# A change to a kernel

A Trainium2 kernel in raw Bass. Each change is traced through the code before it is run; then its result is given, and at the end why.

## The inputs

From the reference program:

~~~python
kernel_name = 'mk_flamingo_gated_d2_seqx_r8_cdb7c4'
~~~

The reference program's inputs, by name, type and shape:

~~~text
x: float32 [64, 128, 128]
ctx_1024: float32 [64, 120, 128]
mask_BxS2_if1: int32 [64, 120]
g_xattn: float32 [2]
g_ffn: float32 [2]
L0_xattn_ln_gamma: float32 [128]
L0_xattn_ln_beta: float32 [128]
L0_xattn_W_in: float32 [128, 1024]
L0_xattn_W_out: float32 [1024, 128]
L0_xattn_b_out: float32 [128]
L0_ffn_Wg_s: float32 [256, 128]
L0_ffn_Wu_s: float32 [256, 128]
L0_ffn_Wd_s: float32 [128, 256]
L0_ffn_Wg: float32 [8, 256, 128]
L0_ffn_Wu: float32 [8, 256, 128]
L0_ffn_Wd: float32 [8, 128, 256]
L0_ffn_Wr: float32 [8, 128]
L0_ffn_rb: float32 [8]
L1_xattn_Wq: float32 [128, 1024]
L1_xattn_bq: float32 [1024]
L1_xattn_Wk: float32 [128, 1024]
L1_xattn_bk: float32 [1024]
L1_xattn_Wv: float32 [128, 1024]
L1_xattn_bv: float32 [1024]
L1_xattn_Wo: float32 [1024, 128]
L1_xattn_bo: float32 [128]
L1_ffn_gate_w: float32 [8, 128]
L1_ffn_correction_bias: float32 [8]
L1_ffn_Wg: float32 [8, 128, 64]
L1_ffn_Wu: float32 [8, 128, 64]
L1_ffn_Wd: float32 [8, 64, 128]
L1_ffn_Wg_s: float32 [128, 64]
L1_ffn_Wu_s: float32 [128, 64]
L1_ffn_Wd_s: float32 [64, 128]
~~~

## The kernel

This version passes the check below. Parts that the changes do not touch are left out, as marked.

~~~python
from contextlib import ExitStack
import concourse.bass as bass
from concourse import mybir
F32 = mybir.dt.float32
I32 = mybir.dt.int32
ALU = mybir.AluOpType
ACT = mybir.ActivationFunctionType
AX_X = mybir.AxisListType.X
B, S, D = 64, 128, 128
SC = 120
H, DH = 16, 64
HD = H * DH
MT = HD // 128
NB = 4
G = B // NB
T = NB * S
TC = NB * SC
E = 8
I0 = 256
U0 = E + 1
U1 = E // 2 + 1
# ... lines 22 to 24 left out
NORM2_MIN = 1e-19
MASKED = -1e30
ROUTE_SCALE = 2.5
HB = 4
# ... lines 29 to 41 stand in the diff
    "F0": LN1 | {"xn2": NB, "route": 7, "gate": 1, "craw_in": 16, "mask_in": 16},
# ... lines 43 to 54 stand in the diff
    return sum(RAISED[s].get(sem, 0) for s, _ in stages)
class At:
    def __init__(self, section, index, t):
        self.section, self.index, self.t = section, index, t
    def stage(self):
# ... lines 60 to 65 stand in the diff
        if self.section is LOOP:
            each = raised(LOOP, sem)
            n = raised(FIRST, sem) + raised(LOOP[: self.index], sem) + k
            return self.t * each + n if each else n
        return raised(FIRST, sem) + TRIPS * raised(LOOP, sem) + raised(LAST[: self.index], sem) + k
def run_stages(eng, programs):
    for n, (stage, d) in enumerate(FIRST):
        programs.get(stage, nothing)(d, At(FIRST, n, 0))
    with eng.Fori(0, TRIPS) as t:
        for n, (stage, d) in enumerate(LOOP):
            programs.get(stage, nothing)(t + d, At(LOOP, n, t))
    for n, (stage, d) in enumerate(LAST):
        programs.get(stage, nothing)(TRIPS + d, At(LAST, n, 0))
def nothing(g, at):
    pass
def s_job(n):
# ... lines 82 to 87 stand in the diff
def ot_job(k):
    return 2 + 2 * MT + min(2 * k + AV_LAG - T_LAG + 1, BLK) + k
def u0_job(u, half):
    return half if u == 0 else 2 + 3 * (u - 1) + half
def y0_job(u):
    return 3 * u + 4 if u < U0 - 1 else 3 * u + 2
def u1_job(u):
    return (0, 1)[u] if u < 2 else 3 * u - 3
def y1_job(u, part=0):
    if u == 0:
        return 2
    return (3 * u + 1 if u < U1 - 1 else 3 * u) + part
def flamingo_kernel(nc, x, ctx_in, mask, g_xattn, g_ffn, ln_gamma, ln_beta, w_in, w_out, b_out,
                    w0g, w0u, w0d, w0r, r0b, wq, bq, wk, bk, wv, bv, wo, bo,
                    w1r, c1b, w1g, w1u, w1d, w1gs, w1us, w1ds, out, scratch):
    with ExitStack() as ctx:
        def sb(name, shape, dt=F32):
            return ctx.enter_context(nc.sbuf_tensor(name, shape, dt))
        def sem(name):
            return ctx.enter_context(nc.semaphore(name))
# ... lines 108 to 113 left out
        w0g_sb = sb("w0g_sb", [128, U0, I0])
# ... lines 115 to 119 left out
        w0r_sb = sb("w0r_sb", [128, E])
        w1r_sb = sb("w1r_sb", [128, E])
# ... lines 122 to 132 left out
        ident = sb("ident", [128, 128])
        causal = sb("causal", [128, SC])
        halves = sb("halves", [128, 2])
        before = sb("before", [128, E, E])
# ... lines 137 to 152 left out
        xn = {k: sb(f"xn_{k}", [128, NB, D]) for k in ("L0A", "F0", "L1", "F1")}
        xT = sb("xT", [128, T])
        xTf = sb("xTf", [128, T])
        xT3 = sb("xT3", [128, T])
        cT = sb("cT", [128, NB, SC])
        qT = sb("qT", [128, MT, T])
        kz = sb("kz", [128, NB, MT, 2, SC])
        v_sb = sb("v_sb", [SC, NB, HD])
        qsq = sb("qsq", [128, 2, T])
# ... lines 162 to 180 left out
        vsq = sb("vsq", [SC, HD])
        sg = oT[:].rearrange("p a b q -> p a (b q)")
        lgt = sb("lgt", [128, NB, E])
        gth = sb("gth", [128, NB, E])
        lgt1 = sb("lgt1", [128, NB, E])
        gth1 = sb("gth1", [128, NB, E])
# ... lines 187 to 200 left out
        PA = ctx.enter_context(nc.psum_tensor("PA", [128, A_BANKS, 512], F32))
        PD = ctx.enter_context(nc.psum_tensor("PD", [128, D_BANKS, 512], F32))
        PM = ctx.enter_context(nc.psum_tensor("PM", [128, 512], F32))
        w_attn0 = sem("w_attn0")
        w_small = sem("w_small")
        w_ffn0 = sem("w_ffn0")
        w_attn1 = sem("w_attn1")
        w_ffn1 = sem("w_ffn1")
        const = sem("const")
        gated = sem("gated")
        scaled = sem("scaled")
        bvb = sem("bvb")
        bias1_full = sem("bias1_full")
        a_full, a_done = sem("a_full"), sem("a_done")
        d_full, d_done = sem("d_full"), sem("d_done")
        m_full, m_done = sem("m_full"), sem("m_done")
        x_loaded, c_loaded = sem("x_loaded"), sem("c_loaded")
# ... lines 218 to 224 stand in the diff
        zadd, vs_ready, tanh_ready = sem("zadd"), sem("vs_ready"), sem("tanh_ready")
        res = sem("res")
        mask_ready = sem("mask_ready")
        rmax, exp_ready, rsum, pnorm = sem("rmax"), sem("exp_ready"), sem("rsum"), sem("pnorm")
        route, gate_ready, route1, gate1_ready = sem("route"), sem("gate_ready"), sem("route1"), sem("gate1_ready")
        added = sem("added")
        out_written = sem("out_written")
# ... lines 232 to 235 left out
        SMALL = [(gamma_sb[:], ln_gamma.rearrange("(p a) -> p a", a=1)), (beta_sb[:], ln_beta.rearrange("(p a) -> p a", a=1)),
# ... lines 237 to 242 left out
                 (bq_sb[:], bq), (bk_sb[:], bk), (bv_sb[:], bv), (w0r_sb[:], w0r), (w1r_sb[:], w1r)]
# ... lines 244 to 247 left out
        def _(sp):
            for dst, src in SMALL:
                sp.dma_start(dst, src).then_inc(w_small, 16)
            def s_n(g, at):
# ... lines 252 to 259 left out
            def s_l0a(g, at):
# ... lines 261 to 266 left out
                if at.section is FIRST and at.index > 1:
# ... lines 268 to 272 left out
                    sp.dma_start(w1u_sb[:, U1 - 1, 0:64], w1us).then_inc(w_ffn1, 16)
                    for p in range(2):
                        sp.dma_start(w1d_sb[64 * p:64 * p + 64, 0:U1 - 1, p, :], w1d[p]).then_inc(w_ffn1, 16)
                    sp.dma_start(w1d_sb[0:64, U1 - 1, 0, :], w1ds).then_inc(w_ffn1, 16)
            def s_q(g, at):
                sp.wait_ge(d_done, at("d_done", 1))
                sp.dma_start(scratch[g], qrowT[:]).then_inc(scr_written, 16)
                sp.wait_ge(scr_written, at("scr", 16))
                for n in range(RING):
                    load_logs(g, n)
            def s_l0b(g, at):
                for k in range(2 * NB):
                    if k >= 2:
                        sp.wait_ge(d_done, at("d_done", av_job(k - 2) + 1))
                    rows = scratch[g, NB * H + k * 8:NB * H + k * 8 + 8, :].rearrange("(m r) q -> r m q", r=2)
                    for p in range(2):
                        sp.dma_start(ab[64 * p:64 * p + 64, k % 2, :, :],
                                     rows[p].unsqueeze(0).broadcast_to([64, NB, S])).then_inc(ab_loaded[k % 2], 16)
                    for n in (2 * k + RING, 2 * k + RING + 1):
                        if n < BLK:
                            sp.wait_ge(d_done, at("d_done", s_job(n - RING) + 1))
                            load_logs(g, n)
            def s_f0(g, at):
                if at.section is not FIRST:
                    sp.wait_ge(mask_ready, at("mask"))
                    sp.wait_ge(a_done, at("a_done"))
                sp.dma_start(c_raw[:], c_g[g]).then_inc(craw_loaded, 16)
                sp.dma_start(mask_in[:], mask_g[g].rearrange("(a n) -> a n", a=1).broadcast_to([128, TC])).then_inc(mask_loaded, 16)
# ... lines 301 to 307 stand in the diff
        @block.gpsimd
        def _(pool):
            for tile, value in ((ident, 0.0), (causal, 0.0), (halves, 0.0), (before, 1.0), (before4, 1.0),
                                (eps4, LN_EPS), (minus_half, -0.5), (w1d_sb, 0.0), (n2, 1.0)):
                pool.memset(tile[:], value).then_inc(const, 1)
            pool.memset(kz[:], 0.0).then_inc(const, 1)
            pool.wait_ge(const, 10)
            pool.affine_select(out=ident[:], in_=ident[:], compare_op=ALU.not_equal, fill=1.0, base=0,
# ... lines 316 to 323 left out
            pool.affine_select(out=before[:], in_=before[:], compare_op=ALU.is_ge, fill=0.0, base=-1,
# ... lines 325 to 328 left out
            def rstd_of(at, k, n, src, dst, parts=128):
                pool.tensor_tensor(rst[0:parts, dst, :], src, eps4[0:parts, :], ALU.add).then_inc(rstd, 1)
                pool.wait_ge(rstd, at("rstd", k + 1))
                pool.tensor_tensor(rst[0:parts, dst, :], rst[0:parts, dst, :], minus_half[0:parts, :], ALU.pow).then_inc(rstd, 1)
            def p_n(g, at):
# ... lines 334 to 345 left out
            def p_ln(at, slot):
                pool.wait_ge(aggr, at("aggr", NB))
                rstd_of(at, 0, 2, mv[:, (slot - 3) * NB:(slot - 2) * NB, 1], slot)
            def p_l0a(g, at):
# ... lines 350 to 363 stand in the diff
                    pool.wait_ge(zq_loaded[n % RING], at("zq_in", 16 * (n // RING + 1)))
                    blk = er[0:SC, n % RING, :].rearrange("p (h q) -> p h q", h=HB)
                    pool.tensor_tensor(blk, blk, zk[:, n * HB:(n + 1) * HB].unsqueeze(2).broadcast_to([SC, HB, S]),
                                       ALU.add).then_inc(zadd, 1)
                p_ln(at, 5)
            def p_l1(g, at):
                for n in range(BLK):
                    blk = er[:, n % RING, 0:HB * SC].rearrange("p (h k) -> p h k", h=HB)
                    pool.wait_ge(rsum, at("rsum", n + 1))
                    pool.tensor_tensor(blk, blk, rrc[:, n % RING, :].unsqueeze(2).broadcast_to([128, HB, SC]),
# ... lines 374 to 388 stand in the diff
                nc.scalar.activation(cT[:], bank(at, 1)[:, 0:TC].rearrange("p (b k) -> p b k", b=NB), ACT.Identity,
                                     bias=beta_sb[:, 0:1], scale=gamma_sb[:, 0:1]).then_inc(a_done, 1)
                def square(b):
                    act.wait_ge(d_done, at("d_done", 2 * b + 2))
                    if b >= 1:
                        act.wait_ge(kn2_ready, at("kn2", b))
                    nc.scalar.activation(vsq[:], v_sb[:, b, :], ACT.Square).then_inc(vsq_ready, 1)
                for m in range(MT):
                    nc.scalar.activation(qT[:, m, :], bank(at, 2 + m), ACT.Copy).then_inc(a_done, 1)
# ... lines 398 to 408 stand in the diff
                nc.scalar.activation(rn0[:], lg2[:], ACT.Exp, scale=-0.5).then_inc(logs, 1)
            def a_l0b(g, at):
                for n in range(BLK):
                    act.wait_ge(zadd, at("zadd", n + 1))
                    nc.scalar.activation(er[0:SC, n % RING, :], er[0:SC, n % RING, :], ACT.Tanh).then_inc(tanh_ready, 1)
            def a_l1(g, at):
                act.wait_ge(w_small, N_SMALL)
                nc.scalar.activation(xT[:], bank(at, 0), ACT.Copy).then_inc(a_done, 1)
                nc.scalar.activation(cT[:], bank(at, 1)[:, 0:TC].rearrange("p (b k) -> p b k", b=NB),
                                     ACT.Copy).then_inc(a_done, 1)
                for m in range(MT):
                    nc.scalar.activation(qT[:, m, :], bank(at, 2 + 2 * m), ACT.Identity,
                                         bias=bq_sb[:, m:m + 1]).then_inc(a_done, 1)
                    src = bank(at, 3 + 2 * m)[:, 0:TC].rearrange("p (b k) -> p b k", b=NB)
                    nc.scalar.activation(kz[0:64, :, m, 0, :], src[0:64], ACT.Identity, bias=bk_sb[0:64, m:m + 1])
                    nc.scalar.activation(kz[64:128, :, m, 1, :], src[64:128], ACT.Identity,
                                         bias=bk_sb[64:128, m:m + 1]).then_inc(a_done, 1)
                for s in range(BLK + AV_LAG):
                    if 1 <= s <= BLK:
                        n = s - 1
                        act.wait_ge(rmax, at("rmax", 2 * n + 2))
                        for i in range(HB):
                            row = er[:, n % RING, i * SC:(i + 1) * SC]
                            last = nc.scalar.activation(row, row, ACT.Exp, bias=nmx[:, n % RING, i:i + 1], scale=DH ** -0.5,
                                                        accum_out=rsm[:, n % RING, i:i + 1])
                        last.then_inc(exp_ready, 1)
                    if T_LAG <= s < BLK + T_LAG:
                        n = s - T_LAG
                        nc.scalar.activation(pT[:, n % RING, :, :], bank(at, t_job(n))[0:SC, :].rearrange(
                            "p (h q) -> p h q", h=HB), ACT.Copy).then_inc(a_done, 1)
                    if s >= AV_LAG and (s - AV_LAG) % 2 == 0:
                        k = (s - AV_LAG) // 2
                        nc.scalar.activation(oT[:, k % 2, :, :], bank(at, ot_job(k)).rearrange("p (m q) -> p m q", m=NB),
# ... lines 442 to 464 stand in the diff
            dve.wait_ge(gated, 1)
            dve.wait_ge(w_attn0, 32)
            nc.vector.tensor_scalar(wout_sb[:], wout_sb[:], gates[:, 0:1], 0.5, ALU.mult, ALU.mult).then_inc(scaled, 1)
            nc.vector.tensor_scalar(bias0_sb[:], bias0_sb[:], gates[:, 0:1], None, ALU.mult).then_inc(scaled, 1)
            nc.vector.tensor_scalar(bias1_sb[:], bias1_sb[:], gates[:, 1:2], None, ALU.mult).then_inc(scaled, 1)
            def scale_ffn0():
                dve.wait_ge(w_ffn0, 48)
                nc.vector.tensor_scalar(w0d_sb[:], w0d_sb[:], gates[:, 2:3], None, ALU.mult).then_inc(scaled, 1)
            def scale_rest():
                dve.wait_ge(w_attn1, 64)
                nc.vector.tensor_scalar(wo_sb[:], wo_sb[:], gates[:, 1:2], None, ALU.mult).then_inc(scaled, 1)
                for m in range(MT):
                    nc.vector.tensor_copy(oT[:].rearrange("p a b q -> p (a b) q")[:, m, :],
                                          bv_sb[:, m:m + 1].broadcast_to([128, 128])).then_inc(bvb, 1)
                dve.wait_ge(w_ffn1, 16 * 7)
                nc.vector.tensor_scalar(w1d_sb[:], w1d_sb[:], gates[:, 3:4], None, ALU.mult).then_inc(scaled, 1)
                dve.wait_ge(bias1_full, 1)
# ... lines 482 to 488 stand in the diff
                dve.wait_ge(stat, at("stat", k + NB))
                nc.vector.tensor_copy(held[0:parts, :], stats[0:parts, slot, 0:1])
                for b in range(NB):
                    nc.vector.bn_aggr(mv[0:parts, slot + b, :], stats[0:parts, slot + b, :]).then_inc(aggr, 1)
            def normalise(src, dst, slot, r, parts, ready):
                for b in range(NB):
# ... lines 495 to 500 stand in the diff
                row_stats(at, NB, c_in, NB, SC)
                if at.index:
                    finish_norm(at.before(), x1, xn["F0"], 5, xn1_ready)
                dve.wait_ge(rstd, at("rstd", 7))
                normalise(x_in, xn["L0A"], 0, 3, 128, xn0_ready)
                dve.wait_ge(rstd, at("rstd", 9))
                normalise(c_in, c_in, NB, 4, SC, xn0_ready)
            def v_l0a(g, at):
                def key_norms(b):
                    dve.wait_ge(vsq_ready, at("vsq", b + 1))
                    nc.vector.tensor_reduce(nw[0:SC, 1, b * H:(b + 1) * H],
                                            vsq[:].rearrange("p (h d) -> p h d", h=H), AX_X, ALU.add).then_inc(kn2_ready, 1)
                for j in range(2 * NB):
                    b, half = j // 2, j % 2
                    nc.vector.tensor_copy(v_sb[:, b, half * 512:half * 512 + 512], bank(at, j)[0:SC, :]).then_inc(d_done, 1)
                    if j >= 4 and j % 2 == 0:
                        key_norms((j - 4) // 2)
                    if j == 1 and at.before().stage() == "L1":
# ... lines 519 to 521 left out
                dve.wait_ge(kn2_ready, at("kn2", NB))
                nc.vector.tensor_scalar(n2[0:SC, 1, :], nw[0:SC, 1, :], NORM2_MIN, None, ALU.max).then_inc(nrm, 1)
                dve.wait_ge(m_full, at("m_full", 1))
                nc.vector.tensor_scalar(n2[:, 0, :], PM[:, 0:NB * H], NORM2_MIN, None, ALU.max).then_inc(m_done, 1)
                dve.wait_ge(m_done, at("m_done", 1))
                nc.vector.tensor_scalar(nw[:], n2[:], -0.5, None, ALU.mult).then_inc(nrm, 1)
# ... lines 528 to 546 left out
            def v_l0b(g, at):
# ... lines 548 to 563 left out
            def v_l1(g, at):
                for j in range(2 * NB):
                    b, half = j // 2, j % 2
# ... lines 567 to 618 left out
            def router1(at):
                dve.wait_ge(gate1_ready, at("gate1", 1))
                nc.vector.tensor_scalar(prob1[:], gth1[:], 0.5, 0.5, ALU.mult, ALU.add).then_inc(route1, 1)
# ... lines 622 to 634 left out
            def router1_experts(at):
                ranks(route1, "route1", at, 10, choice, before, E, cmp_a[:], cmp_b[:])
# ... lines 637 to 641 left out
                dve.wait_ge(route1, at("route1", 18))
                nc.vector.reciprocal(wsum[:], wrec[:]).then_inc(route1, 1)
                dve.wait_ge(route1, at("route1", 19))
                nc.vector.tensor_tensor(cw1[:], wsel[:], wsum[:].unsqueeze(2).broadcast_to([128, NB, E]),
# ... lines 646 to 660 stand in the diff
                        router0(at)
                    if u in (3, 4, 5) and at.before().stage() == "R1":
                        (router1, router1_groups, router1_experts)[u - 3](at.before())
                    if u >= 1:
                        y = bank(at, y0_job(u - 1)).rearrange("p (b d) -> p b d", b=NB)
                        if u == 1:
                            nc.vector.tensor_tensor(x2[:], y, x1[:], ALU.add).then_inc(d_done, 1)
                        else:
                            e = u - 2
                            dve.wait_ge(d_done, at("d_done", y0_job(e) + 1))
# ... lines 671 to 673 left out
                            add.then_inc(d_done, 1)
                dve.wait_ge(d_done, at("d_done", D_JOBS["F0"]))
                row_stats(at, 0, x2, 4 * NB, 128)
                if at.section is LAST:
# ... lines 678 to 690 stand in the diff
                        parts = 64 if u == 0 else 128
                        dve.wait_ge(a_done, at("a_done", 1 + u))
                        nc.vector.tensor_tensor(hid[0:parts, u % 2, 0, :], bank(at, u1_job(u))[0:parts, :],
                                                sg[0:parts, u % 2, :], ALU.mult).then_inc(d_done, 1)
                    if u == 1:
                        if at.before().stage() == "R1":
                            router1(at.before())
                            router1_groups(at.before())
                            router1_experts(at.before())
                        y = bank(at, y1_job(0)).rearrange("p (b d) -> p b d", b=NB)
                        store_taken(g, at)
                        nc.vector.tensor_tensor(y_out[:], y, x3[:], ALU.add).then_inc(d_done, 1)
                    if u >= 2:
                        for part in range(2):
                            dve.wait_ge(d_done, at("d_done", y1_job(u - 2, part if u > 2 else 0) + 1))
                            y = bank(at, y1_job(u - 1, part)).rearrange("p (b e d) -> p b e d", b=2, e=2)
                            for r in range(2):
                                e = 2 * (u - 2) + r
                                for b in range(2):
                                    tile = y_out[:, 2 * part + b, :]
                                    step = nc.vector.scalar_tensor_tensor(tile, y[:, b, r, :], cw1[:, 2 * part + b, e:e + 1],
                                                                          tile, ALU.mult, ALU.add)
                                    last = r == 1 and b == 1
                                    step.then_inc(d_done if last else added, 1)
                                if r == 0:
# ... lines 716 to 738 stand in the diff
                return PM
            def turn_tiles(at, k, src, parts, width):
                dst = a_bank(at, k)
                for b in range(NB):
                    last = pe.transpose(dst[:, b * width:b * width + width], src[:, b, :], ident[0:parts, 0:parts])
                last.then_inc(a_full, 1)
            def head_norms(at, m):
                if m == 0:
                    m_bank(at)
                pe.wait_ge(qsq_ready, at("qsq", m + 1))
# ... lines 749 to 756 stand in the diff
                          start=True, stop=True).then_inc(d_full, 1)
            def t_l0a(g, at):
                if at.section is FIRST and at.index == 1:
                    pe.wait_ge(const, N_CONST)
                    pe.wait_ge(w_attn0, 32)
                pe.wait_ge(xn0_ready, at("xn0", -NB))
                turn_tiles(at, 0, xn["L0A"], 128, S)
                pe.wait_ge(xn0_ready, at("xn0"))
                turn_tiles(at, 1, c_in, SC, SC)
                for m in range(MT):
                    pe.matmul(a_bank(at, 2 + m, 1), win_sb[:, m * 128:(m + 1) * 128], xT[:], start=True, stop=True).then_inc(a_full, 1)
                    pe.wait_ge(a_done, at("a_done", 2))
# ... lines 769 to 788 stand in the diff
                    for m in range(MT):
                        last = pe.matmul(PM[:, 0:D], oT[:].rearrange("p a b q -> p (a b) q")[:, m, :], wo_sb[:, m, :],
                                         start=(m == 0), stop=(m == MT - 1))
                    last.then_inc(bias1_full, 1)
                    pe.wait_ge(scaled, 7)
                    pe.wait_ge(w_small, N_SMALL)
            def attention_out(dst, k):
                b = k // 2
                for i in range(8):
                    h = 8 * (k % 2) + i
                    last = pe.matmul(dst[64 * (i % 2):64 * (i % 2) + 64, (i // 2) * S:(i // 2 + 1) * S],
                                     v_sb[:, b, h * DH:(h + 1) * DH], pT[:, (2 * k + i // 4) % RING, i % 4, :],
                                     start=True, stop=True)
                return last
            def project_out(k, weights):
                b, half = k // 2, k % 2
                for i in range(4):
                    last = pe.matmul(PM[:, b * D:(b + 1) * D], oT[:, k % 2, i, :], weights[:, 4 * half + i, :],
                                     start=(half == 0 and i == 0), stop=(half == 1 and i == 3))
                return last
            def t_l0b(g, at):
                pe.wait_ge(scaled, 3)
                for s in range(BLK + 6):
                    if s < BLK:
                        b = s * HB // H
                        if s == 0:
                            pe.wait_ge(a_done, at("a_done"))
                        dst = d_bank(at, s_job(s))
                        for i in range(HB):
                            h = (s * HB + i) % H
                            last = pe.matmul(dst[0:SC, i * S:(i + 1) * S], kz[:, b, h // 2, h % 2, :],
                                             qT[:, h // 2, b * S:(b + 1) * S], start=True, stop=True)
                        last.then_inc(d_full, 1)
                    if s >= 5 and s % 2 == 1 and (s - 5) // 2 < 2 * NB:
# ... lines 823 to 826 left out
                        last = project_out(k, wout_sb)
                        if k == 2 * NB - 1:
                            last.then_inc(m_full, 1)
                    if s >= 3 and s % 2 == 1 and (s - 3) // 2 < 2 * NB:
                        k = (s - 3) // 2
                        pe.wait_ge(vs_ready, at("vs", 0))
                        dst = d_bank(at, av_job(k), s_job(2 * k + 1) + 1)
                        attention_out(dst, k).then_inc(d_full, 1)
            def t_l1(g, at):
                pe.wait_ge(craw_loaded, at("craw_in"))
                pe.wait_ge(xn2_ready, at("xn2"))
                turn_tiles(at, 0, xn["L1"], 128, S)
# ... lines 839 to 845 left out
                for s in range(BLK + AV_LAG + 2):
                    if s < BLK:
                        b = s * HB // H
                        if s == 0:
                            pe.wait_ge(a_done, at("a_done", 2 + 2 * MT))
                        dst = d_bank(at, 2 * NB + s)
                        for i in range(2):
                            t = (s * HB + 2 * i) % H // 2
                            last = pe.matmul(dst[:, i * 2 * SC:(i + 1) * 2 * SC], qT[:, t, b * S:(b + 1) * S],
                                             kz[:, b, t, :, :].rearrange("p r k -> p (r k)"), start=True, stop=True)
                        last.then_inc(d_full, 1)
                    if T_LAG <= s < BLK + T_LAG:
                        n = s - T_LAG
                        dst = a_bank(at, t_job(n))
                        pe.wait_ge(pnorm, at("pnorm", n + 1))
                        for i in range(HB):
                            last = pe.transpose(dst[0:SC, i * S:(i + 1) * S], er[:, n % RING, i * SC:(i + 1) * SC], ident[:])
                        last.then_inc(a_full, 1)
                    if s >= AV_LAG + 2 and s % 2 == 0 and (s - AV_LAG - 2) // 2 < 2 * NB:
                        k = (s - AV_LAG - 2) // 2
                        if k == 0:
                            m_bank(at)
                        pe.wait_ge(a_done, at("a_done", ot_job(k) + 1))
                        last = project_out(k, wo_sb)
                        if k == 2 * NB - 1:
                            last.then_inc(m_full, 1)
                    if s >= AV_LAG and s % 2 == 0 and (s - AV_LAG) // 2 < 2 * NB:
# ... lines 873 to 897 stand in the diff
                        for b in range(NB):
                            for half in range(2):
                                last = pe.matmul(dst[:, b * D:(b + 1) * D], hid[:, (u - 1) % 2, half, b * S:(b + 1) * S],
                                                 w0d_sb[:, w, half, :], start=(half == 0), stop=(half == 1))
                        last.then_inc(d_full, 1)
# ... lines 903 to 910 stand in the diff
                        w, rows = (U1 - 1, 64) if u == 0 else (u - 1, 128)
                        pe.matmul(a_bank(at, u)[0:rows, :], w1g_sb[:, w, 0:rows], xT3[:], start=True, stop=True).then_inc(a_full, 1)
                        pe.matmul(d_bank(at, u1_job(u))[0:rows, :], w1u_sb[:, w, 0:rows], xT3[:], start=True, stop=True).then_inc(d_full, 1)
                    if u == 1:
                        dst = d_bank(at, y1_job(0), u1_job(0) + 1)
                        for b in range(NB):
                            last = pe.matmul(dst[:, b * D:(b + 1) * D], hid[0:64, 0, 0, b * S:(b + 1) * S],
                                             w1d_sb[0:64, U1 - 1, 0, :], start=True, stop=True)
                        last.then_inc(d_full, 1)
                    if u >= 2:
                        for part in range(2):
                            dst = d_bank(at, y1_job(u - 1, part), u1_job(u - 1) + 1)
                            for i in range(2):
                                b = 2 * part + i
# ... lines 925 to 931 stand in the diff
    from concourse import mybir as _mybir
    from concourse.bass_utils import run_bass_kernel_spmd as _run
    w = {k: _np.asarray(v) for k, v in inputs.items()}
    def rows(a):
        return a.reshape(MT, 128, -1).transpose(1, 0, 2)
# ... lines 937 to 940 left out
    arrays = {
# ... lines 942 to 945 left out
        "w0d": _np.concatenate([w["L0_ffn_Wd"], w["L0_ffn_Wd_s"][None]]).reshape(U0, D, 2, 128).transpose(3, 0, 2, 1),
        "w0r": w["L0_ffn_Wr"].T, "r0b": w["L0_ffn_rb"],
        "wq": w["L1_xattn_Wq"], "bq": w["L1_xattn_bq"].reshape(MT, 128).T,
        "wk": w["L1_xattn_Wk"], "bk": w["L1_xattn_bk"].reshape(MT, 128).T,
# ... lines 950 to 964 left out
~~~

## The check

Each version is built for the chip and then run in the instruction-level simulator with its race detector on. The run must end, and the outputs must be finite and agree with the reference within bounds. A version can fail by a data race, a semaphore race, a deadlock, NaN or inf, wrong values, a read of memory that it has not written, or a refusal by the build. The simulator fills memory that was never written with NaN and refuses most reads of bytes that still belong to an earlier tile.

## Change 1, to the kernel above

~~~diff
--- before.py
+++ after.py
@@ -29,13 +29,16 @@
 BLK = NB * H // HB
 A_BANKS, D_BANKS = 4, 3
 RING = 4
-A_JOBS = {"L0A": 2 + MT + 2 * NB, "L1": 2 + 2 * MT + BLK + 2 * NB, "R1": 1, "F0": 1 + 2 * U0, "F1": U1}
-D_JOBS = {"L0A": 2 * NB, "Q": 1, "L0B": BLK + 2 * NB, "L1": 2 * NB + BLK, "F0": 2 * U0 + U0, "F1": U1 + 2 * (U1 - 1) + 1}
-M_JOBS = {"L0A": 1, "L0B": 1, "L1": 1, "R1": 1, "F0": 1}
+A_JOBS = {"L0A": 2 + MT, "KT": 2 * NB, "L1": 2 + 2 * MT + BLK + 2 * NB, "R1": 1, "F0": 1 + 2 * U0,
+          "F0K": 1 + 2 * U0 + 2 * NB, "F1": U1}
+D_JOBS = {"L0A": 2 * NB, "Q": 1, "L0B": BLK + 2 * NB, "L1": 2 * NB + BLK, "R1": 1, "F0": 2 * U0 + U0,
+          "F0K": 2 * U0 + U0, "F1": U1 + 2 * (U1 - 1) + 1}
+M_JOBS = {"L0A": 1, "L0B": 1, "L1": 1, "F0": 1, "F0K": 1}
 LN1 = {"stat": NB, "aggr": NB, "rstd": 2}
 RAISED = {
     "N": {"stat": 2 * NB, "aggr": 2 * NB, "rstd": 9, "xn0": 2 * NB, "x_in": 16, "c_in": 16},
-    "L0A": {"vsq": NB, "kn2": NB, "qsq": MT, "nrm": 8, "logs": 2, "vs": NB},
+    "L0A": {"vsq": NB, "kn2": NB, "qsq": MT, "qsq_used": MT - 1, "nrm": 8, "logs": 2},
+    "KT": {"vs": NB},
     "Q": {"scr": 16},
     "L0B": LN1 | {"xn1": NB, "zadd": BLK, "tanh": BLK, "res": 1, "zq_in": 16 * BLK // RING, "ab_in": 32 * NB},
     "L1": LN1 | {"xn3": NB, "mask": 2, "rmax": 2 * BLK, "exp": BLK, "rsum": BLK, "pnorm": BLK, "res": 1},
@@ -43,12 +46,13 @@
     "R1": {"gate1": 1, "route1": 20},
     "F1": {"out": 16, "added": 3 * 2 * (U1 - 1)},
 }
+RAISED["F0K"] = RAISED["F0"] | RAISED["KT"]
 for _s in RAISED:
     RAISED[_s] = RAISED[_s] | {"a_full": A_JOBS.get(_s, 0), "a_done": A_JOBS.get(_s, 0),
                                "d_full": D_JOBS.get(_s, 0), "d_done": D_JOBS.get(_s, 0),
                                "m_full": M_JOBS.get(_s, 0), "m_done": M_JOBS.get(_s, 0)}
-FIRST = [("N", 0), ("L0A", 0), ("Q", 0), ("L0B", 0), ("N", 1), ("L0A", 1), ("F0", 0), ("Q", 1)]
-LOOP = [("L0B", 1), ("N", 2), ("L1", 0), ("L0A", 2), ("R1", 0), ("F0", 1), ("Q", 2), ("F1", 0)]
+FIRST = [("N", 0), ("L0A", 0), ("KT", 0), ("Q", 0), ("L0B", 0), ("N", 1), ("L0A", 1), ("F0K", 0), ("Q", 1)]
+LOOP = [("L0B", 1), ("N", 2), ("L1", 0), ("L0A", 2), ("R1", 0), ("F0K", 1), ("Q", 2), ("F1", 0)]
 LAST = [("L0B", 1), ("L1", 0), ("R1", 0), ("F0", 1), ("F1", 0), ("L1", 1), ("R1", 1), ("F1", 1)]
 TRIPS = G - 2
 def raised(stages, sem):
@@ -60,6 +64,12 @@
         return self.section[self.index][0]
     def before(self):
         return At(self.section, self.index - 1, self.t)
+    def latest(self, stage):
+        return At(self.section, max(n for n in range(self.index) if self.section[n][0] == stage), self.t)
+    def bank(self, done, banks, k):
+        return (raised(self.section[:self.index], done) + k) % banks
+    def freed(self, done, banks, k):
+        return max(k - banks + 1, -raised(self.section[:self.index], done))
     def __call__(self, sem, k=0):
         if self.section is FIRST:
             return raised(FIRST[: self.index], sem) + k
@@ -82,6 +92,10 @@
     return n + sum(1 for k in range(2 * NB) if 2 * k + 3 < n)
 def av_job(k):
     return min(2 * k + 4, BLK) + k
+def g0_job(with_kt, u, half=0):
+    return 1 + 2 * u + half + (min(u, 2 * NB) if with_kt else 0)
+def kt_job(j):
+    return 3 * j + 3
 T_LAG, AV_LAG = 4, 6
 def t_job(n):
     return 2 + 2 * MT + n + sum(1 for k in range(2 * NB) if 2 * k + 1 + AV_LAG - 1 < n + T_LAG)
@@ -218,7 +232,8 @@
         craw_loaded, mask_loaded = sem("craw_loaded"), sem("mask_loaded")
         stat, aggr, rstd = sem("stat"), sem("aggr"), sem("rstd")
         xn0_ready, xn1_ready, xn2_ready, xn3_ready = sem("xn0_ready"), sem("xn1_ready"), sem("xn2_ready"), sem("xn3_ready")
-        vsq_ready, kn2_ready, qsq_ready = sem("vsq_ready"), sem("kn2_ready"), sem("qsq_ready")
+        vsq_ready, kn2_ready = sem("vsq_ready"), sem("kn2_ready")
+        qsq_ready, qsq_used = sem("qsq_ready"), sem("qsq_used")
         nrm, logs, scr_written = sem("nrm"), sem("logs"), sem("scr_written")
         zq_loaded = [sem(f"zq_loaded{i}") for i in range(RING)]
         ab_loaded = [sem(f"ab_loaded{i}") for i in range(2)]
@@ -301,7 +316,7 @@
             def s_f1(g, at):
                 sp.wait_ge(d_done, at("d_done", D_JOBS["F1"]))
                 sp.dma_start(out_g[g], y_out[:]).then_inc(out_written, 16)
-            run_stages(sp, {"N": s_n, "L0A": s_l0a, "Q": s_q, "L0B": s_l0b, "F0": s_f0, "F1": s_f1})
+            run_stages(sp, {"N": s_n, "L0A": s_l0a, "Q": s_q, "L0B": s_l0b, "F0": s_f0, "F0K": s_f0, "F1": s_f1})
             sp.wait_ge(out_written, 16 * G)
             sp.wait_ge(scr_written, 16 * G)
         N_CONST = 16
@@ -350,14 +365,17 @@
                 for m in range(MT):
                     pool.wait_ge(a_done, at("a_done", 2 + m + 1))
                     if m >= 2:
-                        pool.wait_ge(a_full, at("a_full", 2 + m + 2))
+                        pool.wait_ge(qsq_used, at("qsq_used", m - 1))
                     pool.tensor_tensor(qsq[:, m % 2, :], qT[:, m, :], qT[:, m, :], ALU.mult).then_inc(qsq_ready, 1)
-                pool.wait_ge(nrm, at("nrm", 7))
-                pool.wait_ge(a_done, at("a_done", A_JOBS["L0A"]))
+            def scale_values(at, job_of):
+                pool.wait_ge(nrm, at("nrm"))
                 for b in range(NB):
+                    pool.wait_ge(a_full, at("a_full", job_of(2 * b + 1) + 1))
                     val = v_sb[:, b, :].rearrange("p (h d) -> p h d", h=H)
                     pool.tensor_tensor(val, val, rkh[:, b * H:(b + 1) * H].unsqueeze(2).broadcast_to([SC, H, DH]),
                                        ALU.mult).then_inc(vs_ready, 1)
+            def p_kt(g, at):
+                scale_values(at, lambda j: j)
             def p_l0b(g, at):
                 pool.wait_ge(nrm, at("nrm"))
                 for n in range(BLK):
@@ -374,15 +392,17 @@
                                        ALU.mult).then_inc(pnorm, 1)
                 p_ln(at, 6)
             def p_f0(g, at):
+                if at.stage() == "F0K":
+                    scale_values(at, kt_job)
                 p_ln(at, 7)
-            run_stages(pool, {"N": p_n, "L0A": p_l0a, "L0B": p_l0b, "L1": p_l1, "F0": p_f0})
+            run_stages(pool, {"N": p_n, "L0A": p_l0a, "KT": p_kt, "L0B": p_l0b, "L1": p_l1, "F0": p_f0, "F0K": p_f0})
         @block.scalar
         def _(act):
             act.wait_ge(w_small, N_SMALL)
             nc.scalar.activation(gates[:], gates_in[:], ACT.Tanh).then_inc(gated, 1)
             def bank(at, k):
                 act.wait_ge(a_full, at("a_full", k + 1))
-                return PA[:, k % A_BANKS, :]
+                return PA[:, at.bank("a_done", A_BANKS, k), :]
             def a_l0a(g, at):
                 nc.scalar.activation(xT[:], bank(at, 0), ACT.Identity, bias=beta_sb[:, 0:1],
                                      scale=gamma_sb[:, 0:1]).then_inc(a_done, 1)
@@ -398,11 +418,16 @@
                     if m >= 3 and m % 2 == 1:
                         square((m - 3) // 2)
                 square(NB - 1)
+            def keys(at, job, j):
+                b, t0 = j // 2, 4 * (j % 2)
+                src = bank(at, job)[:, 0:4 * SC].rearrange("p (t k) -> p t k", t=4)
+                nc.scalar.activation(kz[0:64, b, t0:t0 + 4, 0, :], src[0:64], ACT.Copy)
+                nc.scalar.activation(kz[64:128, b, t0:t0 + 4, 1, :], src[64:128], ACT.Copy).then_inc(a_done, 1)
+            def a_kt(g, at):
+                log_norms(at.latest("L0A"))
                 for j in range(2 * NB):
-                    b, t0 = j // 2, 4 * (j % 2)
-                    src = bank(at, 2 + MT + j)[:, 0:4 * SC].rearrange("p (t k) -> p t k", t=4)
-                    nc.scalar.activation(kz[0:64, b, t0:t0 + 4, 0, :], src[0:64], ACT.Copy)
-                    nc.scalar.activation(kz[64:128, b, t0:t0 + 4, 1, :], src[64:128], ACT.Copy).then_inc(a_done, 1)
+                    keys(at, j, j)
+            def log_norms(at):
                 act.wait_ge(nrm, at("nrm", 2))
                 nc.scalar.activation(lg2[:], n2[:], ACT.Ln).then_inc(logs, 1)
                 act.wait_ge(logs, at("logs", 1))
@@ -442,23 +467,32 @@
                                              ACT.Copy).then_inc(a_done, 1)
             def a_f0(g, at):
                 nc.scalar.activation(xTf[:], bank(at, 0), ACT.Copy).then_inc(a_done, 1)
+                with_kt = at.stage() == "F0K"
+                if with_kt:
+                    log_norms(at.latest("L0A"))
+                if at.before().stage() == "R1":
+                    act.wait_ge(d_done, at.before()("d_done", 1))
+                    nc.scalar.activation(gth1[:], lgt1[:], ACT.Tanh, scale=0.5).then_inc(gate1_ready, 1)
                 act.wait_ge(m_done, at("m_done", 1))
                 nc.scalar.activation(gth[:], lgt[:], ACT.Tanh, scale=0.5).then_inc(gate_ready, 1)
                 for j in range(2 * U0):
                     if j >= 2:
                         act.wait_ge(d_done, at("d_done", u0_job((j - 2) // 2, j % 2) + 1))
-                    nc.scalar.activation(sg[:, j % 2, :], bank(at, 1 + j), ACT.Silu).then_inc(a_done, 1)
+                    nc.scalar.activation(sg[:, j % 2, :], bank(at, g0_job(with_kt, j // 2, j % 2)), ACT.Silu).then_inc(a_done, 1)
+                    if with_kt and j % 2 == 1 and j // 2 < 2 * NB:
+                        keys(at, kt_job(j // 2), j // 2)
             def a_r1(g, at):
                 nc.scalar.activation(xT3[:], bank(at, 0), ACT.Copy).then_inc(a_done, 1)
-                act.wait_ge(m_done, at("m_done", 1))
-                nc.scalar.activation(gth1[:], lgt1[:], ACT.Tanh, scale=0.5).then_inc(gate1_ready, 1)
             def a_f1(g, at):
+                if at.before().stage() == "R1":
+                    act.wait_ge(d_done, at.before()("d_done", 1))
+                    nc.scalar.activation(gth1[:], lgt1[:], ACT.Tanh, scale=0.5).then_inc(gate1_ready, 1)
                 for j in range(U1):
                     if j >= 2:
                         act.wait_ge(d_done, at("d_done", u1_job(j - 2) + 1))
                     parts = 64 if j == 0 else 128
                     nc.scalar.activation(sg[0:parts, j % 2, :], bank(at, j)[0:parts, :], ACT.Silu).then_inc(a_done, 1)
-            run_stages(act, {"L0A": a_l0a, "L0B": a_l0b, "L1": a_l1, "R1": a_r1, "F0": a_f0, "F1": a_f1})
+            run_stages(act, {"L0A": a_l0a, "KT": a_kt, "F0K": a_f0, "L0B": a_l0b, "L1": a_l1, "R1": a_r1, "F0": a_f0, "F1": a_f1})
         @block.vector
         def _(dve):
             dve.wait_ge(const, N_CONST)
@@ -482,7 +516,7 @@
                 nc.vector.tensor_tensor(bias1_sb[:], PM[:, 0:D], bias1_sb[:], ALU.add).then_inc(scaled, 1)
             def bank(at, k):
                 dve.wait_ge(d_full, at("d_full", k + 1))
-                return PD[:, k % D_BANKS, :]
+                return PD[:, at.bank("d_done", D_BANKS, k), :]
             def row_stats(at, k, src, slot, parts):
                 for b in range(NB):
                     nc.vector.bn_stats(stats[0:parts, slot + b, :], src[:, b, :]).then_inc(stat, 1)
@@ -495,6 +529,8 @@
                     nc.vector.tensor_scalar(dst[:, b, :], src[:, b, :], mv[0:parts, slot + b, 0:1],
                                             rst[0:parts, r, b:b + 1], ALU.subtract, ALU.mult).then_inc(ready, 1)
             def v_n(g, at):
+                if at.section is FIRST and at.index:
+                    scale_ffn0()
                 dve.wait_ge(x_loaded, at("x_in", 16))
                 row_stats(at, 0, x_in, 0, 128)
                 dve.wait_ge(c_loaded, at("c_in", 16))
@@ -646,15 +682,13 @@
                                         ALU.mult).then_inc(route1, 1)
                 dve.wait_ge(route1, at("route1", 20))
             def v_f0(g, at):
-                if at.section is FIRST:
-                    scale_ffn0()
                 dve.wait_ge(m_full, at("m_full", 1))
                 nc.vector.tensor_tensor(lgt[:], PM[:, 0:NB * E].rearrange("p (b e) -> p b e", b=NB),
                                         r0b_sb[:].unsqueeze(1).broadcast_to([128, NB, E]), ALU.add).then_inc(m_done, 1)
                 for u in range(U0 + 1):
                     if u < U0:
                         for half in range(2):
-                            dve.wait_ge(a_done, at("a_done", 2 + 2 * u + half))
+                            dve.wait_ge(a_done, at("a_done", g0_job(at.stage() == "F0K", u, half) + 1))
                             nc.vector.tensor_tensor(hid[:, u % 2, half, :], bank(at, u0_job(u, half)), sg[:, half, :],
                                                     ALU.mult).then_inc(d_done, 1)
                     if u == 1:
@@ -678,13 +712,12 @@
                     finish_norm(at, x2, xn["L1"], 7, xn2_ready)
             def v_q(g, at):
                 nc.vector.tensor_copy(qrowT[:], bank(at, 0)[:, 0:128]).then_inc(d_done, 1)
-                if at.before().stage() == "F0":
+                if at.before().stage() == "F0K":
                     finish_norm(at.before(), x2, xn["L1"], 7, xn2_ready)
-                if at.section is FIRST and at.index > 2:
+                if at.section is FIRST and at.before().stage() == "F0K":
                     scale_rest()
             def v_r1(g, at):
-                dve.wait_ge(m_full, at("m_full", 1))
-                nc.vector.tensor_copy(lgt1[:], PM[:, 0:NB * E].rearrange("p (b e) -> p b e", b=NB)).then_inc(m_done, 1)
+                nc.vector.tensor_copy(lgt1[:], bank(at, 0)[:, 0:NB * E].rearrange("p (b e) -> p b e", b=NB)).then_inc(d_done, 1)
             def v_f1(g, at):
                 for u in range(U1 + 1):
                     if u < U1:
@@ -716,23 +749,19 @@
                                     dve.wait_ge(added, at("added", 3 * (2 * (u - 2) + part) + 2))
             def store_taken(g, at):
                 dve.wait_ge(out_written, at("out"))
-            run_stages(dve, {"N": v_n, "L0A": v_l0a, "Q": v_q, "L0B": v_l0b, "L1": v_l1, "R1": v_r1, "F0": v_f0, "F1": v_f1})
+            run_stages(dve, {"N": v_n, "L0A": v_l0a, "Q": v_q, "L0B": v_l0b, "L1": v_l1, "R1": v_r1, "F0": v_f0, "F0K": v_f0, "F1": v_f1})
         @block.tensor
         def _(pe):
-            def a_bank(at, k, needs=0):
-                if k == 0:
-                    if not (at.section is FIRST and at.index == 1):
-                        pe.wait_ge(a_done, at("a_done"))
-                elif max(k - A_BANKS + 1, needs) > 0:
-                    pe.wait_ge(a_done, at("a_done", max(k - A_BANKS + 1, needs)))
-                return PA[:, k % A_BANKS, :]
-            def d_bank(at, k, needs=0):
-                if k == 0:
-                    if not (at.section is FIRST and at.index == 1):
-                        pe.wait_ge(d_done, at("d_done"))
-                elif max(k - D_BANKS + 1, needs) > 0:
-                    pe.wait_ge(d_done, at("d_done", max(k - D_BANKS + 1, needs)))
-                return PD[:, k % D_BANKS, :]
+            def a_bank(at, k, needs=-10 ** 6):
+                done = at("a_done", max(at.freed("a_done", A_BANKS, k), needs))
+                if at.section is not FIRST or done > 0:
+                    pe.wait_ge(a_done, done)
+                return PA[:, at.bank("a_done", A_BANKS, k), :]
+            def d_bank(at, k, needs=-10 ** 6):
+                done = at("d_done", max(at.freed("d_done", D_BANKS, k), needs))
+                if at.section is not FIRST or done > 0:
+                    pe.wait_ge(d_done, done)
+                return PD[:, at.bank("d_done", D_BANKS, k), :]
             def m_bank(at):
                 if not (at.section is FIRST and at.index == 1):
                     pe.wait_ge(m_done, at("m_done"))
@@ -749,8 +778,10 @@
                 for b in range(NB):
                     last = pe.matmul(PM[:, b * H + 2 * m:b * H + 2 * m + 2], qsq[:, m % 2, b * S:(b + 1) * S], halves[:],
                                      start=True, stop=True)
-                if m == MT - 1:
-                    last.then_inc(m_full, 1)
+                last.then_inc(m_full if m == MT - 1 else qsq_used, 1)
+            def last_head_norms(at):
+                head_norms(at, MT - 2)
+                head_norms(at, MT - 1)
             def values(at, k, weights):
                 b, half = k // 2, k % 2
                 pe.matmul(d_bank(at, k)[0:SC, :], cT[:, b, :], weights[:, half * 512:half * 512 + 512],
@@ -769,20 +800,23 @@
                     values(at, m, win_sb)
                     if m >= 2:
                         head_norms(at, m - 2)
+            def turn_keys(at, job, j):
+                b, t0 = j // 2, 4 * (j % 2)
+                dst = a_bank(at, job)
+                for i in range(4):
+                    last = pe.transpose(dst[:, i * SC:(i + 1) * SC], v_sb[:, b, (t0 + i) * 128:(t0 + i + 1) * 128],
+                                        ident[0:SC, 0:SC])
+                last.then_inc(a_full, 1)
+            def t_kt(g, at):
+                pe.wait_ge(d_done, at("d_done"))
                 for j in range(2 * NB):
-                    b, t0 = j // 2, 4 * (j % 2)
-                    pe.wait_ge(d_done, at("d_done", 2 * b + 2))
-                    dst = a_bank(at, 2 + MT + j)
-                    for i in range(4):
-                        last = pe.transpose(dst[:, i * SC:(i + 1) * SC], v_sb[:, b, (t0 + i) * 128:(t0 + i + 1) * 128],
-                                            ident[0:SC, 0:SC])
-                    last.then_inc(a_full, 1)
-                    if j < 2:
-                        head_norms(at, MT - 2 + j)
+                    turn_keys(at, j, j)
+                    if j == 1:
+                        last_head_norms(at.latest("L0A"))
             def t_q(g, at):
                 pe.wait_ge(nrm, at("nrm", -2))
                 pe.transpose(d_bank(at, 0)[:, 0:128], qrow[:].rearrange("p a b -> p (a b)"), ident[:]).then_inc(d_full, 1)
-                if at.section is FIRST and at.index > 2:
+                if at.section is FIRST and at.before().stage() == "F0K":
                     pe.wait_ge(scaled, 5)
                     pe.wait_ge(bvb, MT)
                     pe.wait_ge(m_done, at("m_done"))
@@ -873,25 +907,30 @@
                         k = (s - AV_LAG) // 2
                         dst = a_bank(at, ot_job(k), t_job(2 * k + 1) + 1)
                         attention_out(dst, k).then_inc(a_full, 1)
-            def router(at, xT_of, weights):
-                m_bank(at)
+            def router(dst, xT_of, weights):
                 for b in range(NB):
-                    last = pe.matmul(PM[:, b * E:(b + 1) * E], xT_of[:, b * S:(b + 1) * S], weights[:], start=True, stop=True)
-                last.then_inc(m_full, 1)
+                    last = pe.matmul(dst[:, b * E:(b + 1) * E], xT_of[:, b * S:(b + 1) * S], weights[:], start=True, stop=True)
+                return last
             def t_f0(g, at):
                 if at.section is FIRST:
                     pe.wait_ge(scaled, 4)
                 pe.wait_ge(xn1_ready, at("xn1"))
                 turn_tiles(at, 0, xn["F0"], 128, S)
+                with_kt = at.stage() == "F0K"
+                if at.before().stage() == "L0A":
+                    last_head_norms(at.before())
+                m_bank(at)
                 pe.wait_ge(a_done, at("a_done", 1))
-                router(at, xTf, w0r_sb)
+                router(PM, xTf, w0r_sb).then_inc(m_full, 1)
                 for u in range(U0 + 1):
                     if u < U0:
                         w = U0 - 1 if u == 0 else u - 1
                         for half in range(2):
                             cols = slice(half * 128, half * 128 + 128)
-                            pe.matmul(a_bank(at, 1 + 2 * u + half), w0g_sb[:, w, cols], xTf[:], start=True, stop=True).then_inc(a_full, 1)
+                            pe.matmul(a_bank(at, g0_job(with_kt, u, half)), w0g_sb[:, w, cols], xTf[:], start=True, stop=True).then_inc(a_full, 1)
                             pe.matmul(d_bank(at, u0_job(u, half)), w0u_sb[:, w, cols], xTf[:], start=True, stop=True).then_inc(d_full, 1)
+                    if with_kt and u < 2 * NB:
+                        turn_keys(at, kt_job(u), u)
                     if u >= 1:
                         w = U0 - 1 if u == 1 else u - 2
                         dst = d_bank(at, y0_job(u - 1), u0_job(u - 1, 1) + 1)
@@ -903,8 +942,11 @@
             def t_r1(g, at):
                 pe.wait_ge(xn3_ready, at("xn3"))
                 turn_tiles(at, 0, xn["F1"], 128, S)
+                if at.before().stage() == "L0A":
+                    last_head_norms(at.before())
+                dst = d_bank(at, 0)
                 pe.wait_ge(a_done, at("a_done", 1))
-                router(at, xT3, w1r_sb)
+                router(dst, xT3, w1r_sb).then_inc(d_full, 1)
             def t_f1(g, at):
                 for u in range(U1 + 1):
                     if u < U1:
@@ -925,7 +967,7 @@
                                 last = pe.matmul(dst[:, i * 256:(i + 1) * 256], hid[:, (u - 1) % 2, 0, b * S:(b + 1) * S],
                                                  w1d_sb[:, u - 2, :, :].rearrange("p r d -> p (r d)"), start=True, stop=True)
                             last.then_inc(d_full, 1)
-            run_stages(pe, {"L0A": t_l0a, "Q": t_q, "L0B": t_l0b, "L1": t_l1, "R1": t_r1, "F0": t_f0, "F1": t_f1})
+            run_stages(pe, {"L0A": t_l0a, "KT": t_kt, "F0K": t_f0, "Q": t_q, "L0B": t_l0b, "L1": t_l1, "R1": t_r1, "F0": t_f0, "F1": t_f1})
 def kernel(**inputs):
     import numpy as _np
     import concourse.bacc as _bacc
~~~

### Trace

1. Hunks in order.
 - Job tables: `A_JOBS` splits `L0A` into 10 jobs plus `KT` 8, and adds `F0K` 27. `D_JOBS` gains `R1` 1 and `M_JOBS` loses it. `qsq_used` is new, and `vs` moves to `KT`/`F0K`.
 - Stage lists: `KT` enters FIRST; `F0K` replaces F0 in FIRST and LOOP.
 - `At`: `latest`, `bank`, `freed`; then `g0_job` and `kt_job`.
 - SP: `F0K` maps to `s_f0`.
 - Pool: the qsq wait changes and `scale_values` moves.
 - ACT: `bank`, `keys`, `log_norms`, and the tanh for `gth1` moves.
 - DVE: `bank`; `scale_ffn0` moves to `v_n`; `v_r1` reads PD; the `v_q` tests change.
 - PE: bank waits, late head norms, key transposes inside F0K, router 1 into PD.

2. Do the job numbers match issue order in F0K? With MT=8, NB=4, U0=9, `g0_job` gives 1,2 for u=0, 4,5 for u=1, 22,23 for u=7 and 25,26 for u=8. `kt_job` gives 3, 6, ..., 24. PE issues turn 0, gates u, then `turn_keys(at, kt_job(u), u)`. ACT takes j=0, j=1, then `keys(at, kt_job(0), 0)`, and so on. Both orders are 0..26, which is 27 jobs. DVE's wait `g0_job(...) + 1` names the silu of that gate. The numbering agrees on all three engines.

3. Can the new rotation hand out a bank too early? Bank is (section base + k) mod 4, and its previous user in the section is k-4, released at count k-3. `freed` returns exactly `k - banks + 1`, floored at minus the section base.
 - KT in FIRST has base 10: k=0 uses bank 2 and waits count 7 of L0A, so job 6 (bank 2) is done.
 - L1 opens PA in LOOP with base 0, so k=0..3 wait at least count 0 relative, meaning everything from the previous trip. One trip has 42+10+1+27+5=85 jobs, so restarting at bank 0 is safe only because of that full wait, and it is there.
 - PD with 3 banks: R1's base in LOOP is 24+24+8=56, bank 2, with wait -2, so L0A job 5 (56-3=53, bank 2) is done.
 - The F0K base is 57; k=2 waits 0, R1's own evacuation. This closes.

4. Old `k == 0` waits covered all earlier work. Does something lose order now?
 - `xT`, `xTf`, `xT3`, `qT` and `kz` are overwritten by ACT only after an `a_full` from a later PE instruction, and the Trainium skill's TensorE page has matmuls completing in program order, so earlier PE reads are finished.
 - `hid` and `v_sb` are rewritten by DVE behind `d_full` in the same way.
 - `sg` at the start of F1 overwrites what DVE read in F0K u=8. PE's last y product waited `u0_job(8, 1) + 1` before F1's gate matmul was issued, and ACT waits for that gate. Ordered.

5. Head norms and `qsq`: for m>=2, Pool waits `qsq_used` at m-1, which head norm m-2 raises. Inside `t_l0a`, m=2..7 issues head norms 0..5; m=7 in Pool needs 6 counts, which are there. Norm 6 raises the seventh, `MT - 1`, and norm 7 raises `m_full`. The last two come in KT at j==1, in `t_r1` (LOOP), or in `t_f0` when L0A comes just before (FIRST). No path issues them twice: in LOOP, F0K's predecessor is R1. PM is untouched between, since router 1 left it, and `m_bank(at)` before router 0 waits for L0A's `m_done`.

6. Is there a deadlock through the moved logs? DVE in `v_l0a` needs `logs`, raised by ACT in F0K after `xTf`.
 - ACT first does R1's `xT3`, which needs xn3. The lines after `if j == 1 and at.before().stage() == "L1"` are left out; they stand early in `v_l0a`, before the norms.
 - PE then runs the head norms, and `d_bank(at, 0)` needs only L0A count 7 (56+1... precisely base minus 2).
 - Correction: R1's base minus 2 is L0A count 6; the count 7 belongs to F0K's k=0. Both come from copies before the `logs` wait.
 - F0K's `turn_tiles` needs xn1, raised in `v_n` before `v_l0a`. `scaled, 4` in FIRST is raised by `scale_ffn0`, now in `v_n`, also before.
 - `m_bank` needs L0A's `m_done`, raised before nrm 2.
 - ACT then meets nrm 2, raises `logs`, and only afterwards waits for R1's `d_done`, which DVE reaches after `v_l0a`.
 
 The order inside `a_f0` is the one that avoids the cycle. In KT, PE's j=0 and j=1 need L0A's eight `d_done`, which DVE raises before its `logs` wait, and a_done counts 7 and 8 of L0A, then the head norms; ACT's log wait can be met before any key copy.

7. Can `scale_ffn0` in `v_n` hang? It waits `w_ffn0, 48`. The DMA lines are left out; a later SP stage could hold them, but SP's printed waits before that point are on Q and L0B work that DVE has already done, and on SP's own store to `scratch`. Nothing printed shows a cycle.

8. Steady F0K: job 9 (keys 2) needs a_done 6, which is silu j=3, needing `d_done` 2 from u=0. DVE raises that from jobs already issued. Job 24 needs a_done 21, which is silu g(6,1) (19+1=20); keys 6 is job 21, count 22, and count 21 lies before it and is met. y0 jobs need hid of the same u only. No cycle.

9. `v_sb`: DVE writes it in L0A and PE transposes it in F0K after R1, F0K d_bank waits. Is the read ordered behind the copies? In F0K no explicit wait stands, but `d_bank` for `u0_job(0, 1)` (k=1) waits -1, which is R1's base 56, all of L0A. It precedes `turn_keys` u=0. In FIRST, k=0 waits -2 and k=1 waits -1 of L0A, leaving the eighth copy (b=3, half 1) unwaited by these two counts; that half is read at u=7, after k=2 at u=1 waited 0. Closed.

10. Pool's scaling overwrites `v_sb[:, b]` after `a_full` of `kt_job(2b+1)+1`, so both transposes of b are complete; nrm at full L0A count gives `rkh`. L0B's `at("vs", 0)`: FIRST gives 4, LOOP trip 0 gives 8, trip t 8+4t, LAST 64. Each equals what KT and F0K have raised. `kz` for the scores is covered by `a_done` in full at s == 0.

11. Router 1: PE writes 32 columns of a PD bank, DVE copies them to `lgt1` with `d_done`, and ACT waits `at.before()("d_done", 1)`. The tanh runs in F0K, LAST F0 and LAST's final F1, once per R1, matching `gate1: 1`. DVE asks for it at u=3 of F0 or u=1 of F1, after ACT can have run it. LAST F1 at index 4 follows F0 and skips it on both sides.

12. `F0K` appears in every dispatcher that had F0. `v_q` and `t_q` both fire `scale_rest` and the bias product only at FIRST index 8; index 3 follows KT. The bias product writes PM after `m_done`, and PE holds on `scaled, 7`.

13. Weighing: no printed line yields a race, cycle or wrong count. The riskiest access is the F0K key transpose reading `v_sb` without its own wait; `d_bank(at, u0_job(u, half))` closes it. The residue is the left-out DMA and nrm lines. The forecast is a pass.

Verdict before the run: it passes the check (chance of passing: 84 in 100).

### Result

The version passed the check.

## Why change 1 passed

A near version deadlocked:

~~~text
DeadlockException: Deadlock detected!
simulate(): machine quiescent with 40 timeline(s) still parked — deadlock:
  core 0 I-1089: parked on SemWait { wait: SyncWait { sync_type: semaphore, id: 140, ant_name: Some("zadd"), wait_mode: sem_ge_imm, wait_value: Some(5), wait_reg: None }, receive_overhead_ns: 8 }
  core 0 I-2430: parked on SemWait { wait: SyncWait { sync_type: semaphore, id: 103, ant_name: Some("w_attn1"), wait_mode: sem_ge_imm, wait_value: Some(64), wait_reg: None }, receive_overhead_ns: 7 }
[cut]
~~~

From that version to this one:

~~~diff
--- before.py
+++ after.py
@@ -530,4 +530,6 @@
                                             rst[0:parts, r, b:b + 1], ALU.subtract, ALU.mult).then_inc(ready, 1)
             def v_n(g, at):
+                if at.section is FIRST and at.index:
+                    scale_ffn0()
                 dve.wait_ge(x_loaded, at("x_in", 16))
                 row_stats(at, 0, x_in, 0, 128)
@@ -681,6 +683,4 @@
                 dve.wait_ge(route1, at("route1", 20))
             def v_f0(g, at):
-                if at.section is FIRST:
-                    scale_ffn0()
                 dve.wait_ge(m_full, at("m_full", 1))
                 nc.vector.tensor_tensor(lgt[:], PM[:, 0:NB * E].rearrange("p (b e) -> p b e", b=NB),
@@ -715,5 +715,5 @@
                 if at.before().stage() == "F0K":
                     finish_norm(at.before(), x2, xn["L1"], 7, xn2_ready)
-                if at.section is FIRST and at.index > 2:
+                if at.section is FIRST and at.before().stage() == "F0K":
                     scale_rest()
             def v_r1(g, at):
@@ -817,5 +817,5 @@
                 pe.wait_ge(nrm, at("nrm", -2))
                 pe.transpose(d_bank(at, 0)[:, 0:128], qrow[:].rearrange("p a b -> p (a b)"), ident[:]).then_inc(d_full, 1)
-                if at.section is FIRST and at.index > 2:
+                if at.section is FIRST and at.before().stage() == "F0K":
                     pe.wait_ge(scaled, 5)
                     pe.wait_ge(bvb, MT)
~~~

Adding `("KT", 0)` to FIRST renumbers the stages: N 0, L0A 1, KT 2, Q 3, L0B 4, N 5, L0A 6, F0K 7, Q 8. In the kernel before the change the Q stages stood at 2 and 7, so `at.index > 2` picked only the second. After the insertion that test is true at 3 and 8. The line that keeps one-time work at index 8 is `at.before().stage() == "F0K"`, in both `v_q` and `t_q`.

The near version still had `at.index > 2`. At index 3 DVE enters `scale_rest` and parks on `w_attn1` at 64, as the message shows. DVE therefore never evacuates L0B's banks. In `s_l0b`, `sp.wait_ge(d_done, at("d_done", s_job(n - RING) + 1))` cannot pass, so `load_logs` stops after the first RING = 4 blocks, Pool adds four times, and ACT parks on `zadd` at 5: exactly the other printed wait. The `w_attn1` DMAs are left out; likely they are issued by SP after this L0B, which closes the cycle. The PE wait `scaled, 5` would likely park too, but it is not among the printed lines.

The other difference, `scale_ffn0` moved from `v_f0` to `v_n`, plays no part in this message. It likely removes a second cycle that the near run never reached: in FIRST, PE waits `scaled, 4` before F0K's `turn_tiles`, ACT raises `logs` only after `xTf`, and `v_l0a`, which stands before `v_f0`, needs `logs` in lines that are left out.

The deciding rule comes from the code and message: an engine's program must not wait for a load that its own later work has to release.

On a chip. No chip run of this version is shown, and a pass in the simulator leaves that open.

The trace in hindsight. The forecast was right. Step 12 decided it: index 3 follows KT and index 8 follows F0K, so `scale_rest` and the bias product run once; it did not follow what the old index test would have done. One sentence of step 8 is false: y0 jobs do not need `hid` of the same u only. `d_bank` takes the larger of its two waits, so job 7, y0 of u=1, waits count 5, which includes DVE's evacuation of job 4, y0 of u=0; DVE does that without waiting for job 7, so step 8's "No cycle" stands. Recounted: 85 A jobs per trip, R1's D base 56, `vs` at 64 in LAST. Step 6 on xn3 and step 7 on the weight loads rested on left-out lines; the pass settles both for the simulator. Step 13 named the `v_sb` read as riskiest, while the near run points at the stage tests.

To carry over. When a stage is inserted into a scheduled list, re-evaluate every test on a stage index for each stage it now matches, and check that the waits of one-time work placed there can be met before that engine's later work.
